# A change to a kernel

A Trainium2 kernel in raw Bass. Each change is traced through the code before it is run; then its result is given, and at the end why.

## The inputs

From the reference program:

~~~python
kernel_name = 'mk_sandwich_d1_jaxref_r4_68f5f3'
_drawn_inputs = setup_inputs
def setup_inputs(seed: int=0):
    np.random.seed(seed)
    _w = jnp.asarray
    def _L0_attn_setup():
        import jax, jax.numpy as jnp
        import numpy as np
        import math
        B, S, E, H = (4, 512, 256, 16)
        HD = E // H
        key = jax.random.key(seed)
        k1, k2, k3 = jax.random.split(key, 3)
        Q = jax.random.normal(k1, (B, S, E), dtype=jnp.float32)
        W_packed = jax.random.normal(k2, (E, 3 * E), dtype=jnp.float32) * (1.0 / math.sqrt(E))
        b_packed = jnp.zeros((3 * E,), dtype=jnp.float32)
        W_out = jax.random.normal(k3, (E, E), dtype=jnp.float32) * (1.0 / math.sqrt(E))
        b_out = jnp.zeros((E,), dtype=jnp.float32)
        return {'Q': Q, 'W_packed': W_packed, 'b_packed': b_packed, 'W_out': W_out, 'b_out': b_out}
    _L0_attn_in = _L0_attn_setup()
    def _L0_ffn_setup():
        import jax, jax.numpy as jnp
        import numpy as np
        B, M, D = (4, 512, 256)
        N, P = (64, 32)
        key = jax.random.key(seed)
        k1, k2, k3, k4 = jax.random.split(key, 4)
        x = jax.random.normal(k1, (B, M, D), dtype=jnp.float32)
        phi = jax.random.normal(k2, (D, N, P), dtype=jnp.float32) * (1.0 / np.sqrt(D))
        W = jax.random.normal(k3, (N, D, D), dtype=jnp.float32) * (1.0 / np.sqrt(D))
        b = jax.random.normal(k4, (N, D), dtype=jnp.float32) * 0.01
        return {'x': x, 'phi': phi, 'W': W, 'b': b}
    _L0_ffn_in = _L0_ffn_setup()
    _d = {'L0_attn_Q': _L0_attn_in['Q'], 'L0_attn_W_packed': _L0_attn_in['W_packed'], 'L0_attn_b_packed': _L0_attn_in['b_packed'], 'L0_attn_W_out': _L0_attn_in['W_out'], 'L0_attn_b_out': _L0_attn_in['b_out'], 'L0_ffn_phi': _L0_ffn_in['phi'], 'L0_ffn_W': _L0_ffn_in['W'], 'L0_ffn_b': _L0_ffn_in['b']}
    _x0 = _d['L0_attn_Q']
    _d['L0_attn_Q'] = jax.random.normal(jax.random.fold_in(jax.random.key(seed), 1), (8, 1024, 256), dtype=_x0.dtype)
    del _x0
    return _d
def setup_inputs(seed=0):
    import zlib
    import numpy as np
    out = dict(_drawn_inputs(seed))
    spreads = {'L0_attn_b_packed': (0.0, 0.1), 'L0_attn_b_out': (0.0, 0.1)}
    factors = {}
    for name, (base, spread) in spreads.items():
        noise = np.random.default_rng([zlib.crc32(name.encode()), seed]).standard_normal(out[name].shape)
        drawn = base * np.exp(spread * noise) if base else spread * noise
        out[name] = jnp.asarray(drawn.astype(out[name].dtype))
    for name, factor in factors.items():
        out[name] = (out[name] * factor).astype(out[name].dtype)
    return out
~~~

## The kernel

This version passes the check below. Parts that the changes do not touch are left out, as marked.

~~~python
from contextlib import ExitStack
import concourse.bass as bass
from concourse import mybir
F32 = mybir.dt.float32
BF16 = mybir.dt.bfloat16
F32R = mybir.dt.float32r
ACT = mybir.ActivationFunctionType
ALU = mybir.AluOpType
AX = mybir.AxisListType
P = 128
HALF = 512
EPS = 1e-5
NEG = -3.0e38
HEADS, HD, QUAD = 16, 16, 4
NQUAD = HEADS // QUAD
# ... lines 16 to 44 left out
class Steps:
    def __init__(self, eng, sem, base, per_body=None):
        self.eng, self.sem, self.base, self.n, self.per_body = eng, sem, base, 0, per_body
# ... lines 48 to 51 left out
    def wait(self):
        self.eng.wait_ge(self.sem, ONE + self.base + self.n)
# ... lines 54 to 95 left out
def rounds(eng, body, total, per, extra=0):
    for j in range(per):
        body(j, j, 0)
    with eng.Fori(1, total // per - 1) as i:
# ... lines 100 to 103 left out
def at_least(u, n):
    return not isinstance(u, int) or u >= n
def is_unit(u, units):
    return not isinstance(u, int) or 0 <= u < units
def project_qkv(nc, x, w_packed, b_packed, ident, parts_out, v_out):
    B, S, E = x.shape
# ... lines 110 to 113 left out
    with Place(nc, "qkv") as place:
# ... lines 115 to 145 left out
        with nc.Block() as block:
            @block.sync
            def _(sp):
# ... lines 149 to 161 left out
                def body(u, j, i):
                    k = j % 2
                    if is_unit(u + AHEAD, UNITS):
                        if at_least(u, 1):
                            sp.wait_ge(xn_ready, ONE + u)
                        load(i, j + AHEAD)
                    columns = u * HALF if isinstance(u, int) else sp.snap(u * HALF)
                    for c in range(QKT):
                        sp.wait_ge(part2_ready, ONE + QKT * u + c + 1)
                        sp.dma_start(parts_out[:, c * P:(c + 1) * P, bass.ds(columns, HALF)].rearrange("i p n -> p i n"),
                                     parts[k][c][:, :, :]).then_inc(parts_stored[k], 16)
                    sp.wait_ge(v_ready, ONE + 2 * u + 2)
                    sp.dma_start(v_out[bass.ds(i * (NBUF // HALVES) + j // HALVES, 1), :, j % HALVES * NT:(j % HALVES + 1) * NT, :]
                                 .rearrange("o p t n -> (o p) t n"),
                                 v_ones[k][:, :, :, :].rearrange("p t h d -> p t (h d)")).then_inc(v_stored[k], 16)
# ... lines 177 to 191 left out
                def body(u, j, i):
                    k = j % 2
                    for c in range(QKT):
                        if c == 1 and (is_unit(u + 2, UNITS)):
                            root(u + 2, k)
                        pool.wait_ge(part1_ready, ONE + QKT * u + c + 1)
                        pool.tensor_tensor(parts[k][c][:, 2, :], rest[c][:, :], parts[k][c][:, 1, :], ALU.subtract).then_inc(part2_ready, 1)
# ... lines 199 to 222 left out
                def body(u, j, i):
                    k, more = j % 2, is_unit(u + 2, UNITS)
                    if more:
                        statistics(u + 2, j + 2, i)
                    for c in range(QKT):
                        dve.wait_ge(part0_ready, ONE + QKT * u + c + 1)
                        if at_least(u, 1):
                            dve.wait_ge(part2_ready, ONE + QKT * u - QKT + c + 1)
                        dve.tensor_tensor(rest[c][:, :], qk[c][:, :], parts[k][c][:, 0, :], ALU.subtract).then_inc(rest_ready, 1)
                        dve.wait_ge(rest_ready, ONE + QKT * u + c + 1)
                        dve.tensor_copy(parts[k][c][:, 1, :], rest[c][:, :]).then_inc(part1_ready, 1)
                        if more and c == 2:
                            normalise(u + 2, j + 2)
                    if at_least(u, 2):
                        dve.wait_ge(v_stored[k], ONE + 16 * stored_before(i, j))
                    for t in range(NT):
                        if t % 2 == 0:
                            dve.wait_ge(v_ps_ready, ONE + 2 * u + t // 2 + 1)
                        ins = dve.tensor_tensor(v_ones[k][:, t, :, 0:HD],
                                                v_ps[t // 2][:, t % 2, :].rearrange("p (h d) -> p h d", d=HD),
                                                b_v[:, :].rearrange("p (h d) -> p h d", d=HD), ALU.add)
                        if t % 2:
                            ins.then_inc(v_ready, 1)
# ... lines 246 to 257 left out
                def body(u, j, i):
                    k = j % 2
                    for c in range(QKT):
                        act.wait_ge(qk_ps_ready, ONE + QKT * u + c + 1)
                        if at_least(u, 1):
                            act.wait_ge(rest_ready, ONE + QKT * u - QKT + c + 1)
                        act.activation(qk[c][:, :], qk_ps[c][:, :], ACT.Identity, bias=b_qk[:, c:c + 1]).then_inc(qk_ready, 1)
                        if c == 0 and at_least(u, 2):
                            act.wait_ge(parts_stored[k], ONE + 16 * QKT * stored_before(i, j))
                        act.wait_ge(qk_ready, ONE + QKT * u + c + 1)
                        act.activation(parts[k][c][:, 0, :], qk[c][:, :], ACT.Copy).then_inc(part0_ready, 1)
                    if is_unit(u + 1, UNITS):
                        turned_away(u + 1, (j + 1) % 2)
# ... lines 271 to 283 left out
                def body(u, j, i):
                    k = j % 2
                    pe.wait_ge(xnT_ready, ONE + u + 1)
                    for c in range(QKT):
                        if at_least(u, 1):
                            pe.wait_ge(qk_ready, ONE + QKT * u - QKT + c + 1)
                        for e in range(ET):
                            ins = pe.matmul(qk_ps[c][:, :], w[:, e, c * P:(c + 1) * P], xnT[k][:, e, :],
                                            start=(e == 0), stop=(e == ET - 1))
                        ins.then_inc(qk_ps_ready, 1)
                    if is_unit(u + 1, UNITS):
                        turn(u + 1, (j + 1) % 2)
                    for t in range(NT):
                        if t % 2 == 0 and at_least(u, 1):
                            pe.wait_ge(v_ready, ONE + 2 * u - 2 + t // 2 + 1)
                        for e in range(ET):
                            ins = pe.matmul(v_ps[t // 2][:, t % 2, :], xnT[k][:, e, t * P:(t + 1) * P], w[:, e, 2 * E:3 * E],
                                            start=(e == 0), stop=(e == ET - 1))
                        if t % 2:
                            ins.then_inc(v_ps_ready, 1)
                rounds(pe, body, UNITS, NBUF)
def attend(nc, parts_in, v_in, identb, mask, out_T):
    B, _, KT, _ = v_in.shape
# ... lines 307 to 309 left out
    with Place(nc, "att") as place:
        sb, ps, sem, sems = place.sb, place.ps, place.sem, place.sems
        q_rows = [sb(f"q{g}", [P, QUAD, S], BF16) for g in range(NQUAD)]
        k_rows = [sb(f"k{g}", [P, QUAD, S], BF16) for g in range(NQUAD)]
        v_ones = [sb(f"v{g}", [P, KT, VW]) for g in range(NQUAD)]
        maskb = sb("maskb", [P, P], BF16)
        gate = sb("gate", [1, 2])
        NPROB = 4
        probs = [sb(f"probs{i}", [P, QUAD, HALF]) for i in range(NPROB)]
        o_sb = sb("o_sb", [P, 2, HALF])
        QT = S // P
        mx = sb("mx", [P, QUAD, QT])
        neg = sb("neg", [P, QUAD * QT])
        neg_rest = sb("neg_rest", [P, QUAD * QT])
        shift = sb("shift", [P, SHIFT_ROWS, QUAD * QT], BF16)
        shift_T = sb("shift_T", [SHIFT_ROWS * QUAD * QT, P], BF16)
        row_ps = [ps(f"row_ps{i}", [P, 2, HALF]) for i in range(2)]
        NCOL = 3
        col_ps = [ps(f"col_ps{i}", [P, HALF]) for i in range(NCOL)]
        o_ps = ps("o_ps", [P, HALF])
        loaded = sems("loaded", NQUAD)
        v_loaded = sems("v_loaded", NQUAD)
        shift_loaded = sems("shift_loaded", NQUAD)
        ones_ready, ones_copied, gate_open = sem("ones_ready"), sem("ones_copied"), sem("gate_open")
        row_ready, row_used = sems("row_ready", 2), sems("row_used", 2)
        col_ready, col_used = sems("col_ready", NCOL), sems("col_used", NCOL)
        probs_masked, probs_used = sems("probs_masked", NPROB), sems("probs_used", NPROB)
        o_out = sem("o_out")
        o_stored = sem("o_stored")
        shift_ready = sem("shift_ready")
        dve_step = sem("dve_step")
        DVE_QUAD = 4
        groups = [(qt, (h,)) for qt in reversed(range(HALF // P, QT)) for h in range(QUAD)]
        groups += [(qt, (h, h + 1)) for qt in reversed(range(HALF // P)) for h in range(0, QUAD, 2)]
        NG = len(groups)
        RING = NG // 2
        TURN_AT = 4
        TURNED = (slice(0, SHIFT_ROWS * QUAD * QT), 1, slice(HALF - P // 2, HALF))
        assert TURN_AT % 2 == 0 and len(groups[TURN_AT][1]) == 1 and (groups[TURN_AT][0] + 1) * P <= 2 * HALF - P // 2
        blocks = [(1, kt) for kt in range(KT)] + [(0, kt) for kt in range(KT // 2)]
        NB = len(blocks)
        COLS = NB * QUAD // NCOL
        BLKS = NB // NPROB
        def wait_exp(eng, q, k):
            n = k * QUAD + QUAD - 1
            eng.wait_ge(col_used[n % NCOL], ONE + COLS * q + n // NCOL + 1)
        PV_LAG = 3
        ORDER = [((0, k), k - PV_LAG) for k in range(PV_LAG, NB)] + [((1, k), NB - PV_LAG + k) for k in range(PV_LAG)]
        def block_columns(k):
            c, kt = blocks[k]
            first = max(0, kt * P - c * HALF)
            return c * HALF + first, first, HALF - first, kt * P >= c * HALF
        def paced_rows():
            marks, at = [], 0
            for (_, k), kv in ORDER:
                for h in range(QUAD):
                    at += block_columns(k)[2]
                    marks.append(at)
                at += QUAD * block_columns(kv)[2]
            columns = [(qt + 1) * P * len(heads) + 64 for qt, heads in groups]
            out = []
            for m in marks:
                done = sum(1 for n in range(2 * NG) if sum(columns[:n // 2]) + columns[n // 2] * (n % 2) / 2 <= sum(columns) * m / at)
                out.append(done)
            out[-1] = 2 * NG
            return out
        def masked_before(k):
            return sum(block_columns(j)[3] for j in range(k) if j % NPROB == k % NPROB)
        def gates_before(k):
            return sum(block_columns(j)[3] for j in range(k))
        GATES = gates_before(NB)
        MASKED = [masked_before(NB + i) for i in range(NPROB)]
        def chunks_of(g):
            qt, heads = groups[g]
            n = (qt + 1) * P
            if len(heads) == 2:
                return [(heads[i], i, 0, n, i == 1) for i in range(2)]
            return [(heads[0], 0, 0, HALF, False), (heads[0], 1, HALF, n - HALF, True)]
        def use(q, gi):
            return RING * q + gi // 2
        def turn_use(q):
            if isinstance(q, int) and q == B * NQUAD - 1:
# ... lines 392 to 402 stand in the diff
        place.start_sems()
        with nc.Block() as block:
            @block.sync
            def _(sp):
                def load(q, g, b, used=True):
                    tokens = bass.ds(b * S if isinstance(b, int) else sp.snap(b * S), S)
                    if used:
                        sp.wait_ge(probs_used[NPROB - 1], ONE + BLKS * (q - 3))
                    for rows, parts, base in ((q_rows[g], Q_PART, 0), (k_rows[g], K_PART, HEADS * HD)):
                        for i, part in enumerate(parts):
                            src = parts_in[part, base + g * QUAD * HD:base + (g + 1) * QUAD * HD, tokens]
                            sp.dma_start(rows[i * HD:(i + 1) * HD, :, :],
                                         src.rearrange("(h r) n -> r h n", r=HD)).then_inc(loaded[g], 16)
                    sp.dma_start(v_ones[g][:, :, :],
                                 v_in[bass.ds(b, 1), :, :, g * VW:(g + 1) * VW].rearrange("o p t n -> (o p) t n")
                                 ).then_inc(v_loaded[g], 16)
                def load_shift(q, g):
                    sp.wait_ge(row_used[0], ONE + turn_use(q) + 1)
                    sp.dma_start(q_rows[g][SCORE_ROWS:SCORE_ROWS + SHIFT_ROWS, :, :],
                                 shift_T[:, :]).then_inc(shift_loaded[g], 16)
                def store(q, g, b):
                    sp.wait_ge(o_out, ONE + 2 * q + 2)
                    sp.dma_start(out_T.rearrange("b r n -> (b r) n")[bass.ds(q * P, P), :], flat(o_sb[:, :, :])
                                 ).then_inc(o_stored, 16)
                for g in range(3):
                    load(g, g, 0, used=False)
                load_shift(0, 0)
                def body(b, g, two, three):
                    q = b * NQUAD + g
                    if three:
                        load(q + 3, (g + 3) % NQUAD, b + (g + 3) // NQUAD)
                    if not (isinstance(b, int) and g == NQUAD - 1):
                        load_shift(q + 1, (g + 1) % NQUAD)
                    store(q, g, b)
                quad_loop(sp, body)
                sp.wait_ge(o_stored, ONE + 16 * B * NQUAD)
            @block.gpsimd
            def _(pool):
                pool.tensor_copy(maskb[:, :], mask[:, :]).then_inc(ones_ready, 1)
                pool.memset(gate[:, :], 0.0).then_inc(gate_open, 1)
                pool.wait_ge(gate_open, ONE + 1)
                def body(b, g, two, three):
                    q = b * NQUAD + g
                    for k in range(NB):
                        _, first, width, diagonal = block_columns(k)
                        i = k % NPROB
                        if diagonal:
                            pool.wait_ge(gate_open, ONE + 1 + GATES * q + gates_before(k))
                            wait_exp(pool, q, k)
                            pool.tensor_tensor(gate[:, 1:2], gate[:, 0:1], gate[:, 0:1], ALU.add).then_inc(gate_open, 1)
                            pool.affine_select(out=probs[i][:, :, 0:P], in_=probs[i][:, :, 0:P], compare_op=ALU.is_ge, fill=0.0,
                                               base=0, pattern=[[0, QUAD], [1, P]], channel_multiplier=-1).then_inc(probs_masked[i], 1)
                quad_loop(pool, body)
            @block.scalar
            def _(act):
                def exponentials(q, k):
                    _, first, width, diagonal = block_columns(k)
                    i = k % NPROB
                    act.wait_ge(probs_used[i], ONE + BLKS * q + k // NPROB)
                    for h in range(QUAD):
                        n = k * QUAD + h
                        slot = n % NCOL
                        act.wait_ge(col_ready[slot], ONE + COLS * q + n // NCOL + 1)
                        ins = act.activation(probs[i][:, h, 0:width], col_ps[slot][:, 0:width], ACT.Exp, scale=float(HD) ** -0.5)
                        ins.then_inc(col_used[slot], 1)
                def evacuate(q, n):
                    k = (KT, NB)[n] - 1
                    act.wait_ge(probs_used[k % NPROB], ONE + BLKS * q + k // NPROB + 1)
                    act.wait_ge(o_stored, ONE + 16 * q)
                    act.activation(o_sb[:, 1 - n, :], o_ps[:, :], ACT.Copy).then_inc(o_out, 1)
                act.wait_ge(ones_ready, ONE + 2)
                for g in range(1, NQUAD):
                    act.activation(ones_rows(g), ones_rows(0), ACT.Copy).then_inc(ones_copied, 1)
                for k in range(PV_LAG):
                    exponentials(0, k)
                def body(b, g, two, three):
                    q = b * NQUAD + g
                    for (ahead, k), kv in ORDER:
                        if not ahead or two or g == NQUAD - 2:
                            exponentials(q + ahead, k)
                        if kv == KT - 1:
                            evacuate(q, 0)
                    evacuate(q, 1)
                quad_loop(act, body)
            @block.vector
            def _(dve):
                def reduce_group(q, gi, before):
                    qt, heads = groups[gi]
                    n = (qt + 1) * P
                    slot = gi % 2
                    dve.wait_ge(row_ready[slot], ONE + use(q, gi) + 1)
                    if len(heads) == 2:
                        src, dst = row_ps[slot][:, :, 0:n], mx[:, heads[0]:heads[0] + 2, qt]
                    else:
                        src, dst = flat(row_ps[slot][:, :, :])[:, 0:n], mx[:, heads[0], qt:qt + 1]
                    ins = dve.tensor_reduce(dst, src, AX.X, ALU.max)
                    if before is not None and gi == TURN_AT:
                        ins = turn_shift(before)
                    ins.then_inc(row_used[slot], 1)
                def turn_shift(before):
                    g, b = before
                    dve.wait_ge(shift_loaded[g], ONE + 16 * b)
                    return dve.tensor_copy(shift_T[:, :], row_ps[0][TURNED].bitcast(BF16))
                def split_maxima(q):
                    dve.wait_ge(row_used[0], ONE + use(q, NG - 2) + 1)
                    dve.wait_ge(row_used[1], ONE + use(q, NG - 1) + 1)
                    step = Steps(dve, dve_step, q * DVE_QUAD, DVE_QUAD)
                    mxf = flat(mx[:, :, :])
                    step.done(dve.tensor_scalar(shift[:, 0, :], mxf, -1.0, None, ALU.mult))
                    step.done(dve.tensor_scalar(neg[:, :], mxf, -1.0, None, ALU.mult))
                    step.wait()
                    step.done(dve.tensor_tensor(neg_rest[:, :], neg[:, :], shift[:, 0, :], ALU.subtract))
                    step.wait()
                    step.done(dve.tensor_copy(shift[:, 1, :], neg_rest[:, :]))
                    step.wait()
# ... lines 518 to 526 left out
                def body(b, g, two, three):
                    q = b * NQUAD + g
                    before = (g, b + 1)
                    if two:
                        for gi in range(NG):
                            reduce_group(q + 2, gi, before)
                        split_maxima(q + 2)
                    elif g == NQUAD - 2:
                        dve.wait_ge(row_ready[0], ONE + turn_use(q + 1) + 1)
                        turn_shift(before).then_inc(row_used[0], 1)
                quad_loop(dve, body)
            @block.tensor
            def _(pe):
                def row_chunk(q, g, n):
# ... lines 541 to 553 left out
                    if part == 1:
                        if gi == TURN_AT and not (isinstance(q, int) and q == 0):
# ... lines 556 to 588 left out
                def body(b, g, two, three):
                    q = b * NQUAD + g
                    g2, b2 = (g + 2) % NQUAD, b + (g + 2) // NQUAD
                    if two:
                        pe.wait_ge(loaded[g2], ONE + 16 * 12 * (b2 + 1))
                    done = 0
                    for n, ((ahead, k), kv) in enumerate(ORDER):
                        if not two and g == NQUAD - 2 and n == 0:
                            pe.wait_ge(row_used[0], ONE + turn_use(q + 1))
                            turn(q + 1).then_inc(row_ready[0], 1)
                        for h in range(QUAD):
                            if not ahead:
                                scores(q, g, k, h)
                            elif two or g == NQUAD - 2:
                                if k == 0 and h == 0:
                                    pe.wait_ge(shift_loaded[(g + 1) % NQUAD], ONE + 16 * (b + (g + 1) // NQUAD + 1))
                                scores(q + 1, (g + 1) % NQUAD, k, h)
                            if two:
                                rows_until(q + 2, g2, done, PACE[n * QUAD + h])
                                done = PACE[n * QUAD + h]
                        pv(q, g, b, kv)
                    assert not two or done == 2 * NG
# ... lines 611 to 616 left out
                pe.wait_ge(ones_copied, ONE + NQUAD - 1)
# ... lines 618 to 621 left out
def close_attention(nc, x, att_T, w_out, b_out, ident, inverse_out, x1_out, xf_out, xfT, phi, phi_sb):
    B, S, E = x.shape
# ... lines 624 to 626 left out
    with Place(nc, "close") as place:
# ... lines 628 to 675 left out
        with nc.Block() as block:
            @block.sync
            def _(sp):
                def place_of(i, j):
                    b, j = (i + j // NBUF) * (NBUF // HALVES) + j % NBUF // HALVES, j % NBUF
                    return bass.ds(b if isinstance(b, int) else sp.snap(b), 1), slice(j % HALVES * HALF, (j % HALVES + 1) * HALF)
# ... lines 682 to 701 left out
                def body(u, j, i):
                    if is_unit(u + AHEAD, UNITS):
                        load(i, j + AHEAD, at_least(u, NBUF - AHEAD))
                    if is_unit(u - 1, UNITS):
                        first = (u - 1) * HALF
                        rows = bass.ds(first if isinstance(u, int) else sp.snap(first), HALF)
                        sp.wait_ge(xf_ready, ONE + u)
                        sp.dma_start(tokens_of(x1_out, rows), x1[(j - 1) % NBUF][:, :, :]).then_inc(x1_stored[(j - 1) % NBUF], 16)
                        sp.dma_start(tokens_of(xf_out, rows), xf[(j - 1) % 2][:, :, :]).then_inc(xf_stored[(j - 1) % 2], 16)
# ... lines 711 to 723 left out
                def body(u, j, i):
                    if is_unit(u, UNITS):
                        pool.wait_ge(ve_ready[0], ONE + u + 1)
                        pool.tensor_tensor(rstd[0][j % 2][:, :], moments[0][j % 2].ve[:, :], minus_half[:, :], ALU.pow).then_inc(rstd_ready[0], 1)
                    if is_unit(u - 1, UNITS):
                        k = (j - 1) % 2
                        pool.wait_ge(ve_ready[1], ONE + u)
                        pool.tensor_tensor(rstd[1][k][:, :], moments[1][k].ve[:, :], minus_half[:, :], ALU.pow).then_inc(rstd_ready[1], 1)
                    if is_unit(u, UNITS):
                        pool.wait_ge(hn_ready, ONE + u + 1)
                        pool.wait_ge(x_ready[j], ONE + 16 * (i + 1))
                        pool.tensor_tensor(x1[j][:, :, :], x1[j][:, :, :], xs[j][:, :, :], ALU.add).then_inc(x1_ready, 1)
                    if is_unit(u + 2, UNITS):
                        divide(u + 2, j + 2, i)
                rounds(pool, body, UNITS, NBUF, extra=1)
            @block.vector
            def _(dve):
                def body(u, j, i):
                    now, before = is_unit(u, UNITS), is_unit(u - 1, UNITS)
                    at = 0 if isinstance(u, int) and u == 0 else 2 * STEPS * u - STEPS
# ... lines 744 to 771 left out
            def _(act):
                with act.Fori(0, UNITS) as u:
# ... lines 774 to 791 left out
                def body(u, j, i):
                    if is_unit(u + 1, UNITS):
                        project(u + 1, j + 1)
                    if is_unit(u - 1, UNITS):
                        pe.wait_ge(xf_ready, ONE + u)
                        if at_least(u, 2):
                            pe.wait_ge(xfT_ready, ONE + u - 1)
                        for e in range(ET):
                            for t in range(NT):
                                ins = pe.transpose(turned[e][:, t * P:(t + 1) * P], xf[(j - 1) % 2][:, t, e * P:(e + 1) * P], ident[:, :])
                        ins.then_inc(turned_ready, 1)
                rounds(pe, body, UNITS, NBUF, extra=1)
def dispatch_and_experts(nc, res, xf_in, phi, w_exp, b_exp, ident, y_out, logits_out):
    B, S, E = xf_in.shape
# ... lines 806 to 810 left out
    with Place(nc, "disp") as place:
# ... lines 812 to 840 left out
        def use(c, what, i):
# ... lines 842 to 844 left out
            if isinstance(at, int) and at == 0:
                return slot, logits_only.index((what, i))
            if isinstance(at, int) and at == CHUNKS:
                seen = [x for x in seen if x[0] != "L"]
            return slot, (at - 1) * len(USES[slot]) + len(logits_only) + seen.index((what, i))
        def chunk_loop(eng, body, last):
            body(0, False)
            with eng.Fori(1, CHUNKS) as c:
# ... lines 853 to 855 left out
        with nc.Block() as block:
# ... lines 857 to 874 left out
                def body(c, before):
                    for t in range(STORE_AT):
                        store_logits(c, t)
                    if before:
                        store(c - 1)
                    load_experts(c)
                    for t in range(STORE_AT, MT):
                        store_logits(c, t)
# ... lines 883 to 890 left out
            def _(dve):
                PER_CHUNK = 3 * MT
                buf = lambda t: probs[t % NPROB][:, :, :]
                def logits(c, t, step):
# ... lines 895 to 899 left out
                    if not (isinstance(c, int) and c == 0 and t < NPROB):
# ... lines 901 to 907 left out
                def sums(c, t, step):
# ... lines 909 to 912 left out
                    if not (isinstance(c, int) and c == 0 and t < 2):
# ... lines 914 to 924 left out
                def body(c, before):
                    step = Steps(dve, dve_step, 1 + c * PER_CHUNK, PER_CHUNK)
                    for t in range(MT):
                        if before and t == 3:
                            add_bias(c - 1, 1)
                        logits(c, t, step)
                        sums(c, t, step)
                        if before and t == 3:
                            add_bias(c - 1, 0)
                    step.end()
# ... lines 935 to 940 left out
            def _(act):
# ... lines 942 to 950 left out
                def keep(c, t):
                    slot, _ = use(c, "L", t)
                    act.wait_ge(logits_read, ONE + MT * c + t + 1)
                    if not (isinstance(c, int) and c == 0 and t < 2):
                        act.wait_ge(logits_stored[t % 2], ONE + 16 * (c * (MT // 2) + t // 2))
                    act.activation(kept[t % 2][:, :, :], ring[slot][:, :, :], ACT.Copy).then_inc(ring_used[slot], 1)
                def body(c, before):
                    for t in range(MT):
                        act.wait_ge(shifted, ONE + MT * c + t + 1)
                        act.activation(probs[t % NPROB][:, :, :], probs[t % NPROB][:, :, :], ACT.Exp).then_inc(exp_ready, 1)
                        keep(c, t)
                        if before and t == 1:
                            slots_away(c - 1)
                        if before and t == 2:
                            turned(c - 1)
# ... lines 966 to 970 left out
            def _(pool):
                def body(c, before):
                    for t in range(MT):
                        n = MT * c + t
                        pool.wait_ge(inverse_ready, ONE + n + 1)
                        pool.tensor_tensor(probs[t % NPROB][:, :, :], probs[t % NPROB][:, :, :],
                                           inverse[t % 2][:, :].unsqueeze(1).to_broadcast([P, B, P]), ALU.mult).then_inc(probs_ready, 1)
                body(0, False)
                with pool.Fori(1, CHUNKS) as c:
# ... lines 980 to 1023 left out
                def body(c, before):
                    logits(c, 0)
                    if before:
                        slots(c - 1, MT - 2)
                    logits(c, 1)
                    if before:
                        slots(c - 1, MT - 1)
                    logits(c, 2)
                    slots(c, 0)
                    if before:
                        turn_slots(c - 1)
                    slots(c, 1)
                    if before:
                        experts(c - 1, 1)
                    logits(c, 3)
                    if before:
                        experts(c - 1, 0)
                    for t in range(4, MT):
                        logits(c, t)
                        slots(c, t - 2)
# ... lines 1044 to 1050 left out
def combine(nc, logits, row_max, y_in, x1, ident, out):
    B, CHUNKS, _, E = y_in.shape
# ... lines 1053 to 1060 left out
    with Place(nc, "comb") as place:
# ... lines 1062 to 1090 left out
        def batches(eng, body):
            for j in range(2):
                body(j, j)
            with eng.Fori(1, B // 2 - 1) as i:
# ... lines 1095 to 1099 left out
        with nc.Block() as block:
            @block.sync
            def _(sp):
                def load_rows(b, t):
                    if t >= MT:
                        if isinstance(b, int) and b == B - 1:
                            return
                        b, t = b + 1, t - MT
                    if not (isinstance(b, int) and b == 0 and t < NROW):
# ... lines 1109 to 1111 left out
                def load_y(b, g):
                    if isinstance(b, int) and b >= B:
# ... lines 1114 to 1134 left out
                def body(b, j):
                    for t in range(MT):
                        if t == 0:
                            if at_least(b, 1):
                                store(b - 1, 0)
                            load_x1(b, 0)
                        if t == NT:
                            if at_least(b, 1):
                                store(b - 1, 1)
                            load_x1(b, 1)
                        if t % 2 == 0:
                            load_y(b + 1, t // 2)
                        load_rows(b, t + NROW)
# ... lines 1148 to 1153 left out
            def _(act):
                def exponentials(b, t):
                    if t >= MT:
                        if isinstance(b, int) and b == B - 1:
# ... lines 1158 to 1161 left out
                    if not (isinstance(b, int) and b == 0 and t < NROW):
# ... lines 1163 to 1165 left out
                def high(b, t, s):
                    m = SIDES * (MT * b + t) + s
                    act.wait_ge(turned_ready, ONE + m + 1)
                    if not (isinstance(b, int) and b == 0 and t == 0):
                        act.wait_ge(used, ONE + m - SIDES + 1)
                    act.activation(hi[s][:, :, :], turned[s][:, :, :], ACT.Copy).then_inc(hi_ready, 1)
                def quotient(b, t):
                    if t < 0:
                        if isinstance(b, int) and b == 0:
# ... lines 1175 to 1187 left out
                def body(b, j):
                    for t in range(MT):
                        high(b, t, 0)
                        quotient(b, t - 1)
                        high(b, t, 1)
                        exponentials(b, t + 2)
# ... lines 1194 to 1196 left out
            def _(pool):
                pool.memset(minus_half[:, :], -0.5).then_inc(const_ready, 1)
                pool.wait_ge(const_ready, ONE + 1)
                with pool.Fori(0, B) as b:
# ... lines 1201 to 1208 left out
            def _(dve):
                def split_y(b, g, k):
                    if isinstance(b, int) and b >= B:
# ... lines 1212 to 1220 left out
                def invert(b, t):
                    n, k = MT * b + t, t % NROW
                    dve.wait_ge(exp_ready, ONE + n + 1)
                    if not (isinstance(b, int) and b == 0 and t < NROW):
# ... lines 1225 to 1246 left out
                def body(b, j):
                    for t in range(MT):
                        u, s = HALVES * b + t // NT - 1, (t // NT - 1) % HALVES
                        before = t >= NT or at_least(b, 1)
                        invert(b, t)
                        low(b, t, 0)
                        if t % NT == 1 and before:
                            statistics(u, s)
                        low(b, t, 1)
                        if t % NT == 2 and before:
                            normalise(u, s)
                        if t % 2:
                            split_y(b + 1, t // 2, (j + 1) % 2)
# ... lines 1260 to 1263 left out
            def _(pe):
                def turn(b, t, s):
                    if t >= MT:
                        if isinstance(b, int) and b == B - 1:
# ... lines 1268 to 1272 left out
                    if not (isinstance(b, int) and b == 0 and t == 0):
# ... lines 1274 to 1277 left out
                def products(b, t, s, k):
# ... lines 1279 to 1282 left out
                    if s == 0 and not (isinstance(b, int) and b == 0 and t < 2):
# ... lines 1284 to 1292 left out
                def body(b, j):
                    for t in range(MT):
                        for s in range(SIDES):
                            products(b, t, s, j)
                            turn(b, t + 1, s)
                batches(pe, body)
def block_kernel(nc, x, w_packed, b_packed, w_out, b_out, phi, w_exp, b_exp, out):
    B, S, E = x.shape
# ... lines 1301 to 1339 left out
~~~

## The check

Each version is built for the chip and then run in the instruction-level simulator with its race detector on. The run must end, and the outputs must be finite and agree with the reference within bounds. A version can fail by a data race, a semaphore race, a deadlock, NaN or inf, wrong values, a read of memory that it has not written, or a refusal by the build. The simulator fills memory that was never written with NaN and refuses most reads of bytes that still belong to an earlier tile.

## Change 1, to the kernel above

~~~diff
--- before.py
+++ after.py
@@ -392,11 +392,9 @@
                 return use(q + 1, 0)
             return use(q + 1, TURN_AT)
         def quad_loop(eng, body):
-            with eng.Fori(0, B - 1) as b:
+            for b in range(B):
                 for g in range(NQUAD):
-                    body(b, g, True, True)
-            for g in range(NQUAD):
-                body(B - 1, g, g < NQUAD - 2, g < NQUAD - 3)
+                    body(b, g, b < B - 1 or g < NQUAD - 2, b < B - 1 or g < NQUAD - 3)
         TWO_ONES = 1 + 0x3F80 / 2 ** 23
         def ones_rows(g):
             return k_rows[g][SCORE_ROWS:P, :, :].rearrange("p h n -> p (h n)").bitcast(F32)
~~~

### Trace

1. The diff has one hunk, in `quad_loop`. It replaces `with eng.Fori(0, B - 1) as b` and the separate last pass by a Python `for b in range(B)`. The flags become `b < B - 1 or g < NQUAD - 2` and `b < B - 1 or g < NQUAD - 3`. It touches the bodies of sync, gpsimd, scalar, vector and tensor in `attend`, and through `b` and `q` every wait threshold and DMA index there. No buffer, bank or semaphore is added.

2. Sizes. The input is (8, 1024, 256), so B = 8, S = 1024, KT = 8, QT = 8. `blocks` has 8 + 4 = 12 entries, so NB = 12, BLKS = 3, COLS = 16. `groups` has 16 + 8 = 24 entries and RING = 12.

3. Flags. For b = 0..6 both are True, as in the old loop. For b = 7 they are g < 2 and g < 1, as in the old tail. The multiset and order of (b, g) are the same: 32 quads. The flags close.

4. Type of `b`. In the old loop `b` was a loop register for batches 0..6 and a Python int only at 7. Now it is an int throughout. Does any body distinguish the two?
 - `load`: `b * S if isinstance(b, int) else sp.snap(b * S)` gives the same value. With `three`, the largest batch asked for is 7 (b = 6, g = 3, or b = 7, g = 0), so the offset stays in bounds.
 - `turn_use`: the test is `q == B * NQUAD - 1`, only q = 31, so ints below it take the same path as registers.
 - `row_chunk`: `not (isinstance(q, int) and q == 0)`. The body passes q + 2 ≥ 2, so the turn is still issued.
 - `sync` body: `if not (isinstance(b, int) and g == NQUAD - 1): load_shift(q + 1, (g + 1) % NQUAD)`. This one does not test for the last batch by value; being an int stood for it.

5. Trips of that sync line.
 - Before the loop: `load_shift(0, 0)` adds 16 to `shift_loaded[0]`.
 - b = 0, g = 0, 1, 2: `load_shift` for quads 1, 2, 3 adds 16 each to `shift_loaded[1]`, `[2]`, `[3]`.
 - b = 0, g = 3: `isinstance(0, int)` and g == 3 hold, so `load_shift(4, 0)` is skipped. The register version issued it.
 - b = 1..6, g = 3: skipped as well; b = 7, g = 3 was always skipped.
 So `shift_loaded[0]` ends at ONE + 16. The other three still reach ONE + 128 in the program text.

6. Who waits on `shift_loaded[0]`? In the tensor body at b = 0, g = 3, `two` is True. At n = 9, ORDER gives (1, 0), so k = 0, and h = 0 executes `pe.wait_ge(shift_loaded[(g + 1) % NQUAD], ONE + 16 * (b + (g + 1) // NQUAD + 1))`. That is `shift_loaded[0]` ≥ ONE + 16 * (0 + 1 + 1) = ONE + 32. The only increment gives ONE + 16. Could another line add to it? The only `then_inc(shift_loaded[g], 16)` printed is in `load_shift`, and its only callers are the preamble and the skipped line. The wait is never met.

7. Does an earlier point fail instead? Quads 0, 1, 2 run with the same instructions and thresholds as before, and their ahead waits use `shift_loaded[1..3]` ≥ ONE + 16, which arrives. Could `shift_T` be overwritten with something still reading it? In the vector body at q = 3, `turn_shift((3, 1))` waits `shift_loaded[3]` ≥ ONE + 16, met by quad 3's DMA, then writes. The next overwrite, at q = 4, waits `shift_loaded[0]` ≥ ONE + 32 and blocks too. No race opens.

8. Could stale shift rows be used, giving wrong values? `scores(4, 0, ...)` stands behind the unmet PE wait, so nothing reads them.

9. The others behind it. Scalar stops in `exponentials(4, 0)` on `col_ready`. Sync waits in `store` of quad 3 for `o_out` ≥ ONE + 8, which needs the remaining `pv` of quad 3, after PE's wait. Gpsimd waits for exponentials of quad 4. The Trainium skill's page on debugging hangs lists an unsatisfiable set of semaphore waits as a usual kernel-level cause, which is this shape.

10. Remaining places. `Steps` takes an int base q * 4; its `end` is left out. `bass.ds(q * P, P)` with an int goes up to row 3968 + 128 = 4096 of 8 * 512, in bounds.

11. Weighing: the missing `load_shift(4, 0)` is certain on every schedule, and TensorE is forecast to stop in quad 3 at a threshold of ONE + 32 against ONE + 16. No race or bad read precedes it, so a hang is the forecast.

Verdict before the run: it deadlocks (chance of passing: 2 in 100).

### Result

The version deadlocked.

~~~text
DeadlockException: Deadlock detected!
simulate(): machine quiescent with 20 timeline(s) still parked — deadlock:
  core 0 I-10755: parked on SemWait { wait: SyncWait { sync_type: semaphore, id: 133, ant_name: Some("att_shift_loaded0"), wait_mode: sem_ge_imm, wait_value: Some(33), wait_reg: None }, receive_overhead_ns: 12 }
  core 0 I-2470: parked on SemWait { wait: SyncWait { sync_type: semaphore, id: 158, ant_name: Some("att_o_out"), wait_mode: sem_ge_imm, wait_value: Some(9), wait_reg: None }, receive_overhead_ns: 0 }
  core 0 I-3055: parked on SemWait { wait: SyncWait { sync_type: semaphore, id: 148, ant_name: Some("att_col_used1"), wait_mode: sem_ge_imm, wait_value: Some(72), wait_reg: None }, receive_overhead_ns: 35 }
  core 0 I-4410: parked on SemWait { wait: SyncWait { sync_type: semaphore, id: 144, ant_name: Some("att_col_ready0"), wait_mode: sem_ge_imm, wait_value: Some(66), wait_reg: None }, receive_overhead_ns: 8 }
  core 0 I-7937: parked on SemWait { wait: SyncWait { sync_type: semaphore, id: 141, ant_name: Some("att_row_ready1"), wait_mode: sem_ge_imm, wait_value: Some(69), wait_reg: None }, receive_overhead_ns: 7 }
[cut]
~~~

## Trying a fix

Steps 5 and 6 found it: `att_shift_loaded0` is parked at 33, which is ONE + 32, while the skipped `load_shift(4, 0)` leaves ONE + 16. The sync line must test for the last batch by value; the printed `turn_use` and `row_chunk` tests already use values.

~~~diff
--- before.py
+++ after.py
@@ -430,5 +430,5 @@
                     if three:
                         load(q + 3, (g + 3) % NQUAD, b + (g + 3) // NQUAD)
-                    if not (isinstance(b, int) and g == NQUAD - 1):
+                    if not (b == B - 1 and g == NQUAD - 1):
                         load_shift(q + 1, (g + 1) % NQUAD)
                     store(q, g, b)
~~~

`load_shift(q + 1, 0)` is issued again at g = 3 of batches 0 to 6, so `shift_loaded[0]` reaches ONE + 16 * 8 and every wait on it is met; only quad 31 skips. The unrolled order and thresholds then match the old loop. The remaining risk is a left-out body line that also takes an integer `b` or `q` for the last batch, which the first hang could hide. The printed tests make that unlikely. Chance of passing: 93 in 100.

The patched version passed the check.

The run confirms that the value test ends the hang and that no second fault stood behind it in this check; the patched version was not run on a chip. It cures the fault and adds no order beyond the waits of the register loop. The unrolling stays. What goes is the `isinstance` test, so the line now relies on an int `b`. The printed code shows no other place to mend. The left-out body lines that the forecast worried about did not fail here.

## Why change 1 failed

A `wait_ge` can end only if enough increments are issued to bring its semaphore to the threshold. Before the change, `b` was a register in all batches but the last, so `isinstance(b, int)` stood for "last batch" and kept the load in the others. A chip would hang too (not run): the missing increment is absent from the program, and the Trainium skill's page on debugging hangs lists unsatisfiable semaphore waits as a cause.

The trace in hindsight. The forecast of a deadlock was right, and steps 5 and 6 decided it.

Step 7 is false in one detail: it says the overwrite at q = 4 "waits `shift_loaded[0]` ≥ ONE + 32 and blocks too". VectorE never gets there. It parks earlier, in the body of q = 3, on `att_row_ready1` 69 = 1 + 67 + 1, with 67 = 12 * 5 + 7, group 15 of quad 5. Step 9 leaves this engine out.

The result confirms step 9's stops for scalar, sync and gpsimd. Step 10 left `end` of `Steps` open, and step 4 judged `row_chunk` partly on left-out lines; the pass of the patched version shows that neither breaks this check.

To carry over. When a runtime loop is unrolled into Python, search every body for `isinstance` tests on the index, find which passes each one stood for, check that what it guards still runs in the same passes, and recount any increments it guards against the waits that need them.
